# A change to a kernel

A Trainium2 kernel in Tile for eight cores. Each change is traced through the code before it is run; then its result is given, and at the end why.

## The inputs

From the reference program:

~~~python
kernel_name = 'mk_seq_postln_d1_jaxref_r4_91a93c'
~~~

The reference program's inputs, by name, type and shape, before any split over the cores:

~~~text
L0_attn_x: bfloat16 [16, 512, 256]
L0_attn_Wq: bfloat16 [256, 256]
L0_attn_Wk: bfloat16 [256, 256]
L0_attn_Wv: bfloat16 [256, 256]
L0_attn_gq: bfloat16 [16]
L0_attn_gk: bfloat16 [16]
L0_attn_Wo: bfloat16 [256, 256]
L0_attn_bo: bfloat16 [256]
L0_attn_ln_w: bfloat16 [256]
L0_attn_ln_b: bfloat16 [256]
L0_ffn_ln_gamma: bfloat16 [256]
L0_ffn_ln_beta: bfloat16 [256]
L0_ffn_mu: bfloat16 [256, 16, 16]
L0_ffn_scale: bfloat16 [1]
L0_ffn_w1: bfloat16 [16, 256, 64]
L0_ffn_b1: bfloat16 [16, 64]
L0_ffn_w2: bfloat16 [16, 64, 256]
L0_ffn_b2: bfloat16 [16, 256]
~~~

## The kernel

This version passes the check below.

~~~python
import contextlib
import numpy as np
import ml_dtypes
from concourse import mybir, bass
from concourse.libnrt import get_dma_mask_from_physical, PhysicalAddress, logical_to_physical_core_id
A = mybir.ActivationFunctionType
O = mybir.AluOpType
X = mybir.AxisListType.X
BF = mybir.dt.bfloat16
F32 = mybir.dt.float32
THRESH = 0.29514
SHARP = 15.0
EPS = 1e-5
def input_shard_spec():
    return {"L0_attn_x": (("core_a", "core_b", "hbm"), None, None)}
T_HI = float(np.float32(THRESH).astype(ml_dtypes.bfloat16))
T_LO = THRESH - T_HI
def _consts():
    p = np.arange(128)
    a = np.zeros((128, 262), np.float32)
    a[:, 0:128] = np.eye(128)
    a[:, 128:256] = (p[:, None] // 16 == p[None, :] // 16)
    for q in range(2):
        mine = (p // 16) % 2 == q
        a[:, 256 + q] = mine
        a[:, 258 + q] = ~mine & (p % 16 < 2)
        a[:, 260 + q] = np.where(mine, 0.0, np.where(p % 16 == 0, -T_HI, np.where(p % 16 == 1, -T_LO, 0.0)))
    b = np.zeros((128, 768), np.float32)
    s = np.arange(256)
    b[0:8, 0:256] = (p[0:8, None] == s[None, :] // 32)
    b[0:16, 256:512] = (p[0:16, None] == s[None, :] // 16)
    b[0:16, 512:640] = (p[0:16, None] == p[None, :] % 16)
    r = p
    head = 4 * ((r % 32) // 16) + r // 32
    b[:, 640:768] = (p[:, None] // 16 == head[None, :])
    return a.astype(ml_dtypes.bfloat16), b.astype(ml_dtypes.bfloat16)
class Counted:
    def __init__(self, eng):
        self.eng, self.cols = eng, 0
    def matmul(self, out, lhsT, rhs, **kw):
        self.cols += int(np.prod(rhs.shape[1:]))
        return self.eng.matmul(out, lhsT=lhsT, rhs=rhs, **kw)
    def transpose(self, out, in_, ident):
        self.cols += 128
        return self.eng.transpose(out, in_, ident)
def kernel(tc, ins, outs):
    nc = tc.nc
    I = {k.replace("L0_", ""): v for k, v in ins.items()}
    out = outs[0]
    x = I["attn_x"]
    V, S, G = nc.vector, nc.scalar, nc.gpsimd
    T = Counted(nc.tensor)
    ET_ = mybir.EngineType
    with contextlib.ExitStack() as es:
        cp = es.enter_context(tc.tile_pool(name="const", bufs=1))
        wk = es.enter_context(tc.tile_pool(name="work", bufs=2))
        ps = es.enter_context(tc.tile_pool(name="psum", bufs=1, space=bass.MemoryType.PSUM))
        es.enter_context(tc.manual_schedule(engines={ET_.Activation, ET_.PE}))
        banks = {"sc": [ps.tile([128, 1024], F32, name=f"sc{i}") for i in range(2)],
                 "av": [ps.tile([128, 512], F32, name=f"av{i}") for i in range(2)],
                 "mi": [ps.tile([128, 512], F32, name=f"mi{i}") for i in range(2)]}
        turn = {k: 0 for k in banks}
        def psum(kind, shape, dt):
            t = banks[kind][turn[kind] % 2]
            turn[kind] += 1
            n = int(np.prod(shape[1:]))
            ap = t[:] if dt == F32 else t[:].bitcast(dt)
            ap = ap[0:shape[0], 0:n]
            if len(shape) == 3:
                ap = ap.rearrange("p (a b) -> p a b", a=shape[1])
            elif len(shape) == 4:
                ap = ap.rearrange("p (a b c) -> p a b c", a=shape[1], b=shape[2])
            return ap
        def misc(shape, dt=F32):
            return psum("mi", shape, dt)
        def avt(shape, dt=F32):
            return psum("av", shape, dt)
        def big(shape, dt=F32):
            return psum("sc", shape, dt)
        ca, cb = _consts()
        ctab = nc.inline_tensor(ca)
        ctab2 = nc.inline_tensor(cb)
        xt = [cp.tile([128, 4, 256], BF, name=f"x{b}") for b in range(2)]
        xTt = [cp.tile([128, 2, 512], BF, name=f"xT{b}") for b in range(2)]
        xr = [x[b].rearrange("(c p) d -> p c d", p=128) for b in range(2)]
        ct = cp.tile([128, 262], BF, name="ct")
        cu = cp.tile([128, 768], BF, name="cu")
        wqk = cp.tile([128, 2, 512], BF, name="wqk")
        wv = cp.tile([128, 2, 256], BF, name="wv")
        wo = cp.tile([128, 2, 256], BF, name="wo")
        cols = cp.tile([128, 4], BF, name="cols")
        g16 = cp.tile([16, 2], BF, name="g16")
        nc.sync.dma_start(out=xt[0][:, 0:2, :], in_=xr[0][:, 0:2, :])
        S.dma_start(out=ct[:], in_=ctab[:, :])
        nc.sync.dma_start(out=wqk[:, :, 0:256], in_=I["attn_Wq"].rearrange("(k p) n -> p k n", p=128))
        S.dma_start(out=wqk[:, :, 256:512], in_=I["attn_Wk"].rearrange("(k p) n -> p k n", p=128))
        S.preload_act_table_set("natural_log_exp_and_others")
        with nc.allow_non_contiguous_dma(reason="small columns"):
            G.dma_start(out=cols[:, 0:2], in_=I["attn_ln_w"].rearrange("(k p) -> p k", p=128))
            G.dma_start(out=cols[:, 2:4], in_=I["attn_ln_b"].rearrange("(k p) -> p k", p=128))
            G.dma_start(out=g16[:, 0:1], in_=I["attn_gq"].rearrange("(p o) -> p o", o=1))
            G.dma_start(out=g16[:, 1:2], in_=I["attn_gk"].rearrange("(p o) -> p o", o=1))
        nc.sync.dma_start(out=xt[0][:, 2:4, :], in_=xr[0][:, 2:4, :])
        nc.sync.dma_start_transpose(out=xTt[0][:], in_=x[0])
        nc.sync.dma_start(out=wv[:], in_=I["attn_Wv"].rearrange("(k p) n -> p k n", p=128))
        nc.sync.dma_start(out=cu[:], in_=ctab2[:, :])
        nc.sync.dma_start(out=xt[1][:], in_=xr[1])
        nc.sync.dma_start_transpose(out=xTt[1][:], in_=x[1])
        wor = I["attn_Wo"].rearrange("(g q c d) n -> c q d g n", g=2, q=2, c=4, d=16)
        for c in range(4):
            for q in range(2):
                nc.sync.dma_start(out=wo[32 * c + 16 * q:32 * c + 16 * q + 16], in_=wor[c, q])
        rows = cp.tile([128, 3, 256], BF, name="rows")
        for i, k in enumerate(("attn_bo", "ffn_ln_gamma", "ffn_ln_beta")):
            nc.sync.dma_start(out=rows[:, i, :], in_=I[k].rearrange("(o d) -> o d", o=1).to_broadcast([128, 256]))
        scl = cp.tile([128, 1], BF, name="scl")
        nc.sync.dma_start(out=scl[:], in_=I["ffn_scale"].rearrange("(o d) -> o d", o=1).to_broadcast([128, 1]))
        mu = cp.tile([128, 2, 256], BF, name="mu")
        nc.sync.dma_start(out=mu[:], in_=I["ffn_mu"].rearrange("(k p) e s -> p k (e s)", p=128))
        w1 = cp.tile([128, 2, 16, 64], BF, name="w1")
        for k in range(2):
            nc.sync.dma_start(out=w1[:, k], in_=I["ffn_w1"].rearrange("e (k p) h -> k p e h", p=128)[k])
        w2 = cp.tile([128, 8, 256], BF, name="w2")
        nc.sync.dma_start(out=w2[:], in_=I["ffn_w2"].rearrange("(q two) h d -> (two h) q d", two=2))
        b1 = cp.tile([8, 128], BF, name="b1")
        nc.sync.dma_start(out=b1[:], in_=I["ffn_b1"].rearrange("(q two) h -> q (two h)", two=2))
        b2 = cp.tile([16, 256], BF, name="b2")
        nc.sync.dma_start(out=b2[:], in_=I["ffn_b2"][:, :])
        ident = ct[:, 0:128]
        bd = ct[:, 128:256]
        sel8 = cu[0:8, 0:256]
        sel16 = cu[0:16, 256:512]
        epst = cp.tile([128, 1], F32, name="epst")
        V.memset(epst[:], EPS)
        ones = cp.tile([128, 128], BF, name="ones")
        V.memset(ones[:], 1.0)
        mk = cp.tile([128, 6], F32, name="mk")
        V.tensor_copy(mk[:], ct[:, 256:262])
        colf = cp.tile([128, 4], F32, name="colf")
        mhalf = cp.tile([128, 8], F32, name="mhalf")
        G.memset(mhalf[:], -0.5)
        onesf = cp.tile([128, 128], F32, name="onesf")
        G.memset(onesf[:], 1.0)
        every, vpad, hbd = [], [], []
        U32 = mybir.dt.uint32
        I32 = mybir.dt.int32
        for b in range(2):
            vp = cp.tile([128, 4, 2, 256], BF, name=f"vpad{b}")
            G.memset(vp[:].bitcast(U32), 0)
            vpad.append(vp)
        for b in range(2):
            h_ = cp.tile([128, 8, 32], BF, name=f"hbd{b}")
            G.memset(h_[:].bitcast(U32), 0)
            hbd.append(h_)
        for b in range(2):
            every.append(cp.tile([128, 7, 1024], BF, name=f"every{b}"))
        qT = [[cp.tile([128, 2, 512], BF, name=f"qT{b}{p}") for p in range(2)] for b in range(2)]
        kT = [[cp.tile([128, 2, 512], BF, name=f"kT{b}{p}") for p in range(2)] for b in range(2)]
        gs = [cp.tile([128, 2, 512], BF, name=f"gs{b}") for b in range(2)]
        xb = [cp.tile([128, 4, 256], F32, name=f"xb{b}") for b in range(2)]
        gqm = [cp.tile([128, 128], BF, name=f"gqm{p}") for p in range(2)]
        gkm = [cp.tile([128, 8], BF, name=f"gkm{p}") for p in range(2)]
        mus = cp.tile([128, 2, 256], BF, name="mus")
        wvp = cp.tile([128, 2, 256], BF, name="wvp")
        for k in range(2):
            for g in range(2):
                G.tensor_copy(wvp[:, k, 128 * g:128 * g + 128].rearrange("p (c q d) -> p q c d", c=4, q=2),
                              wv[:, k, 128 * g:128 * g + 128].rearrange("p (q c d) -> p q c d", c=4, q=2))
        sclf = cp.tile([128, 1], F32, name="sclf")
        st = [dict() for _ in range(2)]
        def newton(dst, src, n, pool=False):
            y = dst
            t = wk.tile([128, n], F32, name=f"nt{n}")
            V.tensor_scalar(y.bitcast(I32), src.bitcast(I32), 1, None, O.arith_shift_right)
            V.tensor_scalar(y.bitcast(I32), y.bitcast(I32), -1, 0x5F3759DF, O.mult, O.add)
            for _ in range(3):
                if pool:
                    G.tensor_tensor(t[:], y, y, O.mult)
                    G.tensor_tensor(t[:], t[:], src, O.mult)
                    G.tensor_scalar(t[:], t[:], -0.5, 1.5, O.mult, O.add)
                    G.tensor_tensor(y, t[:], y, O.mult)
                else:
                    V.tensor_tensor(t[:], y, y, O.mult)
                    V.scalar_tensor_tensor(t[:], t[:], -0.5, src, O.mult, O.mult)
                    V.scalar_tensor_tensor(y, t[:], 1.5, y, O.add, O.mult)
        def h16(ap):
            return ap.rearrange("p (h d) -> p h d", d=16)
        def prologue0():
            stats = cp.tile([128, 4, 6], F32, name="stats0")
            mv = cp.tile([128, 4, 2], F32, name="mv0")
            lv = cp.tile([128, 4], F32, name="lv0")
            rs = cp.tile([128, 4], F32, name="rs0")
            xh = wk.tile([128, 4, 256], BF, name="xh0", tag="t_xh", bufs=1)
            xnT = wk.tile([128, 2, 512], BF, name="xnT0", tag="t_xnT", bufs=1)
            sq = wk.tile([128, 4, 512], F32, name="sq0", tag="t_sq", bufs=1)
            ss = cp.tile([128, 128], F32, name="ss0")
            rn = cp.tile([128, 128], F32, name="rn0")
            qkh = wk.tile([128, 4, 512], BF, name="qkh0", tag="t_qkh", bufs=1)
            pqs = []
            def lnorm(h):
                for c in (2 * h, 2 * h + 1):
                    V.bn_stats(stats[:, c, :], xt[0][:, c, :])
                    V.bn_aggr(mv[:, c, :], stats[:, c, :])
                s2 = slice(2 * h, 2 * h + 2)
                S.activation(lv[:, s2], mv[:, s2, 1], A.Ln, bias=epst[:])
                S.activation(rs[:, s2], lv[:, s2], A.Exp, scale=-0.5)
                if h == 0:
                    V.tensor_copy(colf[:], cols[:])
            def project(h):
                for c in (2 * h, 2 * h + 1):
                    V.tensor_scalar(xh[:, c, :], xt[0][:, c, :], mv[:, c, 0:1], rs[:, c:c + 1], O.subtract, O.mult)
                for k in range(2):
                    tn = misc([128, 256], BF)
                    for ci in range(2):
                        T.transpose(tn[:, ci * 128:(ci + 1) * 128], xh[:, 2 * h + ci, k * 128:(k + 1) * 128], ident)
                    dst = xnT[:, k, h * 256:(h + 1) * 256]
                    if k == 0:
                        V.tensor_scalar(dst, tn[:], colf[:, 0:1], colf[:, 2:3], O.mult, O.add)
                    else:
                        S.activation(dst, tn[:], A.Identity, scale=colf[:, 1:2], bias=colf[:, 3:4])
                for ci in range(2):
                    c = 2 * h + ci
                    pq = (avt if h == 0 else misc)([128, 512])
                    for k in range(2):
                        T.matmul(pq[:], lhsT=xnT[:, k, c * 128:(c + 1) * 128], rhs=wqk[:, k, :], start=k == 0, stop=k == 1)
                    S.activation(sq[:, c, :], pq[:], A.Square)
                    pqs.append(pq)
            def norm(h):
                for c in (2 * h, 2 * h + 1):
                    V.tensor_reduce(ss[:, c * 32:(c + 1) * 32], h16(sq[:, c, :]), X, O.add)
                sl = slice(64 * h, 64 * h + 64)
                V.tensor_scalar_max(ss[:, sl], ss[:, sl], 1e-24)
                if h == 0:
                    S.activation(rn[:, sl], ss[:, sl], A.Ln)
                    S.activation(rn[:, sl], rn[:, sl], A.Exp, scale=-0.5)
                    S.preload_act_table(A.Sigmoid)
                else:
                    newton(rn[:, sl], ss[:, sl], 64)
                for ci in range(2):
                    c = 2 * h + ci
                    V.tensor_tensor(h16(qkh[:, c, :]), h16(pqs[2 * h + ci][:]),
                                    rn[:, c * 32:(c + 1) * 32].unsqueeze(2).to_broadcast([128, 32, 16]), O.mult)
            def back(h):
                if h == 0:
                    tq, tk = big([128, 2, 256], BF), big([128, 2, 256], BF)
                else:
                    tq, tk = avt([128, 2, 256], BF), avt([128, 2, 256], BF)
                for g in range(2):
                    for ci in range(2):
                        T.transpose(tq[:, g, ci * 128:(ci + 1) * 128], qkh[:, 2 * h + ci, g * 128:(g + 1) * 128], ident)
                    for ci in range(2):
                        T.transpose(tk[:, g, ci * 128:(ci + 1) * 128], qkh[:, 2 * h + ci, 256 + g * 128:256 + (g + 1) * 128], ident)
                yield
                for g in range(2):
                    for p in range(2):
                        dk = kT[0][p][:, g, h * 256:(h + 1) * 256]
                        V.tensor_scalar(dk, tk[:, g, :], mk[:, p:p + 1], mk[:, 4 + p:5 + p], O.mult, O.add)
                    for p in range(2):
                        dq = qT[0][p][:, g, h * 256:(h + 1) * 256]
                        if h == 0:
                            S.activation(dq, tq[:, g, :], A.Identity, scale=mk[:, p:p + 1], bias=mk[:, 2 + p:3 + p])
                        else:
                            V.tensor_scalar(dq, tq[:, g, :], mk[:, p:p + 1], mk[:, 2 + p:3 + p], O.mult, O.add)
            return lnorm, project, norm, back
        def gate_consts():
            pg = avt([128, 2])
            T.matmul(pg[:], lhsT=cu[0:16, 512:640], rhs=g16[:], start=True, stop=True)
            gc = cp.tile([128, 2], F32, name="gc")
            V.tensor_copy(gc[:], pg[:])
            for p in range(2):
                gm = cp.tile([128, 2], F32, name=f"gm{p}")
                V.tensor_scalar(gm[:], gc[:], mk[:, p:p + 1], None, O.mult)
                V.tensor_scalar(gqm[p][:], cu[:, 640:768], gm[:, 0:1], None, O.mult)
                V.tensor_scalar(gkm[p][:], cu[:, 640:768].rearrange("p (h d) -> p h d", d=16)[:, :, 0], gm[:, 1:2], None, O.mult)
        def values(b):
            for c2 in range(2):
                pg = misc([128, 2, 2, 8])
                for c in range(2):
                    cc = c2 * 2 + c
                    for g in range(2):
                        for p in range(2):
                            T.matmul(pg[:, c, g, :], lhsT=kT[b][p][:, g, cc * 128:(cc + 1) * 128], rhs=gkm[p][:], start=p == 0, stop=p == 1)
                gk = wk.tile([128, 2, 16], F32, name="gk")
                V.tensor_copy(gk[:], pg.rearrange("p c g h -> p c (g h)"))
                pv = misc([128, 2, 256])
                for c in range(2):
                    cc = c2 * 2 + c
                    for k in range(2):
                        T.matmul(pv[:, c, :], lhsT=xTt[b][:, k, cc * 128:(cc + 1) * 128], rhs=wvp[:, k, :], start=k == 0, stop=k == 1)
                for q in range(2):
                    dst = vpad[b][:, c2 * 2:c2 * 2 + 2, q, :].rearrange("p c (h q d) -> p c h q d", q=2, d=16)[:, :, :, q, :]
                    sv = pv.rearrange("p c (h q d) -> p c h q d", q=2, d=16)[:, :, :, q, :]
                    sg = gk[:].rearrange("p c (h q) -> p c h q", q=2)[:, :, :, q].unsqueeze(3).to_broadcast([128, 2, 8, 16])
                    V.tensor_tensor(dst, sv, sg, O.mult)
                yield
        def gates(b):
            for g in range(2):
                pg = misc([128, 512])
                for p in range(2):
                    T.matmul(pg[:], lhsT=gqm[p][:], rhs=qT[b][p][:, g, :], start=p == 0, stop=p == 1)
                V.tensor_copy(gs[b][:, g, :], pg[:])
                yield
            for c in range(4):
                G.tensor_tensor(xb[b][:, c, :], xt[b][:, c, :], rows[:, 0, :], O.add)
        def prologue1():
            b = 1
            stats = cp.tile([128, 4, 6], F32, name="stats1")
            mv = cp.tile([128, 4, 2], F32, name="mv1")
            ve = cp.tile([128, 4], F32, name="ve1")
            rs = cp.tile([128, 4], F32, name="rs1")
            xh = wk.tile([128, 4, 256], BF, name="xh1", tag="t_xh", bufs=1)
            xhT = cp.tile([128, 4, 2, 128], BF, name="xhT1")
            xnT = wk.tile([128, 2, 512], BF, name="xnT1", tag="t_xnT", bufs=1)
            for c in range(4):
                V.bn_stats(stats[:, c, :], xt[b][:, c, :])
                V.bn_aggr(mv[:, c, :], stats[:, c, :])
            V.tensor_scalar(ve[:], mv[:, :, 1], EPS, None, O.add)
            G.tensor_tensor(rs[:], ve[:], mhalf[:, 0:4], O.pow)
            yield
            for c in range(4):
                V.tensor_scalar(xh[:, c, :], xt[b][:, c, :], mv[:, c, 0:1], rs[:, c:c + 1], O.subtract, O.mult)
            nc.sync.dma_start_transpose(out=xhT[:].rearrange("p c k t -> p (c k) t"), in_=xh[:].rearrange("p c d -> p (c d)"))
            yield
            for k in range(2):
                V.tensor_scalar(xnT[:, k, :].rearrange("p (c t) -> p c t", c=4), xhT[:, :, k, :], colf[:, k:k + 1], colf[:, 2 + k:3 + k], O.mult, O.add)
            ss = cp.tile([128, 128], F32, name="ss1")
            rn = cp.tile([128, 128], F32, name="rn1")
            qr = wk.tile([128, 4, 512], F32, name="qr1", tag="t_sq", bufs=1)
            qkh = wk.tile([128, 4, 512], BF, name="qkh1", tag="t_qkh", bufs=1)
            qkT = cp.tile([128, 4, 4, 128], BF, name="qkT1")
            for c in range(4):
                pq = misc([128, 512])
                for k in range(2):
                    T.matmul(pq[:], lhsT=xnT[:, k, c * 128:(c + 1) * 128], rhs=wqk[:, k, :], start=k == 0, stop=k == 1)
                V.tensor_copy(qr[:, c, :], pq[:])
                sq = wk.tile([128, 512], BF, name="sq1")
                G.tensor_tensor(sq[:], qr[:, c, :], qr[:, c, :], O.mult)
                V.tensor_reduce(ss[:, c * 32:(c + 1) * 32], h16(sq[:]), X, O.add)
                yield
            for h in range(2):
                hs = slice(64 * h, 64 * h + 64)
                V.tensor_scalar_max(ss[:, hs], ss[:, hs], 1e-24)
                newton(rn[:, hs], ss[:, hs], 64, True)
                for c in (2 * h, 2 * h + 1):
                    V.tensor_tensor(h16(qkh[:, c, :]), h16(qr[:, c, :]),
                                    rn[:, c * 32:(c + 1) * 32].unsqueeze(2).to_broadcast([128, 32, 16]), O.mult)
                cs = slice(2 * h, 2 * h + 2)
                nc.sync.dma_start_transpose(out=qkT[:, cs].rearrange("p c k t -> p (c k) t"), in_=qkh[:, cs, :].rearrange("p c d -> p (c d)"))
                for p in range(2):
                    for (dst, off, cc) in ((kT, 2, 4), (qT, 0, 2)):
                        eng = G if p == 0 else V
                        eng.tensor_scalar(dst[b][p][:, :, 256 * h:256 * h + 256].rearrange("p g (c t) -> p c g t", c=2), qkT[:, cs, off:off + 2, :], mk[:, p:p + 1], mk[:, cc + p:cc + p + 1], O.mult, O.add)
            yield
        avs = {}
        def scores(b, th, g, s, jp):
            t0 = th * 256
            sc = big([128, 2, 2, 256])
            for par in range(2):
                for jj in range(2):
                    j = jp * 2 + jj
                    T.matmul(sc[:, jj, par, :], lhsT=kT[b][par][32 * j:32 * j + 32, g, s * 128:(s + 1) * 128],
                             rhs=qT[b][par][32 * j:32 * j + 32, g, t0:t0 + 256], start=True, stop=True, tile_position=(32 * j, 0))
            rt = wk.tile([128, 2, 2, 256], BF, name="rt", tag="rt", bufs=14)
            S.activation(rt[:], sc[:], A.Sigmoid, scale=SHARP)
            return rt
        def gather(b, th, g, s, jp, rt):
            key = (b, th, g)
            if key not in avs:
                avs[key] = [avt([128, 512]), 0]
            av, n = avs[key]
            av = av[:, 0:256]
            for jj in range(2):
                for par in range(2):
                    c = 2 * jj + par
                    T.matmul(av[32 * c:32 * c + 32, :], lhsT=vpad[b][:, s, jp, g * 128 + 32 * c:g * 128 + 32 * c + 32],
                             rhs=rt[:, jj, par, :], start=n == 0, stop=n == 7, tile_position=(0, 32 * c))
            avs[key][1] = n + 1
            if n == 7:
                if g == 0:
                    st[b][f"coll{th}"] = cp.tile([128, 2, 256], BF, name=f"coll{b}{th}")
                V.tensor_tensor(st[b][f"coll{th}"][:, g, :], av[:], gs[b][:, g, th * 256:th * 256 + 256], O.mult)
        def post(b, th, tail=False):
            d = st[b]
            if th == 0:
                d["x1"] = cp.tile([128, 4, 256], F32, name=f"x1{b}")
                d["xn"] = cp.tile([128, 4, 256], BF, name=f"xn{b}")
                d["xuT"] = cp.tile([128, 2, 512], BF, name=f"xuT{b}")
            coll = d[f"coll{th}"]
            xu = wk.tile([128, 2, 256], BF, name="xu")
            for cc in range(2):
                c = th * 2 + cc
                py = misc([128, 256])
                for g in range(2):
                    T.matmul(py[:], lhsT=coll[:, g, cc * 128:(cc + 1) * 128], rhs=wo[:, g, :], start=g == 0, stop=g == 1)
                z = wk.tile([128, 256], F32, name="z")
                V.tensor_tensor(z[:], py[:], xb[b][:, c, :], O.add)
                stt = wk.tile([128, 6], F32, name="stt")
                mv = wk.tile([128, 2], F32, name="mvz")
                V.bn_stats(stt[:], z[:])
                V.bn_aggr(mv[:], stt[:])
                vv = wk.tile([128, 2], F32, name="vv")
                V.tensor_scalar(vv[:, 0:1], mv[:, 1:2], EPS, None, O.add)
                V.tensor_scalar(vv[:, 1:2], mv[:, 1:2], 1.0 + EPS, EPS * EPS, O.mult, O.add)
                rr = wk.tile([128, 2], F32, name="rr")
                G.tensor_tensor(rr[:], vv[:], mhalf[:, 0:2], O.pow)
                xg = wk.tile([128, 256], F32, name="xg")
                V.scalar_tensor_tensor(xg[:], z[:], mv[:, 0:1], rows[:, 1, :], O.subtract, O.mult)
                xn = d["xn"][:, c, :]
                V.scalar_tensor_tensor(xn, xg[:], rr[:, 1:2], rows[:, 2, :], O.mult, O.add)
                junk = wk.tile([128, 256], F32, name="junk")
                sq = wk.tile([128, 1], F32, name="sqs")
                if tail:
                    S.activation(junk[:], xn, A.Square, accum_out=sq[:])
                else:
                    V.scalar_tensor_tensor(junk[:], xn, 1.0, xn, O.mult, O.mult, accum_out=sq[:])
                V.tensor_scalar_max(sq[:], sq[:], 1e-24)
                rn = wk.tile([128, 1], F32, name="rn2")
                G.tensor_tensor(rn[:], sq[:], mhalf[:, 0:1], O.pow)
                V.tensor_scalar(xu[:, cc, :], xn, rn[:], None, O.mult)
                G.tensor_scalar(d["x1"][:, c, :], z[:], mv[:, 0:1], rr[:, 0:1], O.subtract, O.mult)
                yield
            d["xu"] = xu
        def post_t(b, th, dma=False):
            d = st[b]
            xu = d["xu"]
            if not dma:
                tp = misc([128, 2, 256], BF)
                for k in range(2):
                    for cc in range(2):
                        T.transpose(tp[:, k, cc * 128:(cc + 1) * 128], xu[:, cc, k * 128:(k + 1) * 128], ident)
                V.tensor_copy(d["xuT"][:, :, th * 256:th * 256 + 256], tp[:])
            else:
                for cc in range(2):
                    c = th * 2 + cc
                    nc.sync.dma_start_transpose(out=d["xuT"][:, :, c * 128:(c + 1) * 128], in_=xu[:, cc, :])
        def prep_mu():
            V.tensor_copy(sclf[:], scl[:])
            m2 = wk.tile([128, 2, 256], BF, name="m2")
            G.tensor_tensor(m2[:], mu[:], mu[:], O.mult)
            pn = misc([128, 2])
            for sh in range(2):
                for k in range(2):
                    T.matmul(pn[:, sh:sh + 1], lhsT=m2[:, k, sh * 128:(sh + 1) * 128], rhs=ones[:, 0:1], start=k == 0, stop=k == 1)
            nm = wk.tile([128, 2], F32, name="nm")
            V.tensor_scalar_max(nm[:], pn[:], 1e-24)
            rm = wk.tile([128, 2], F32, name="rm")
            G.tensor_tensor(rm[:], nm[:], mhalf[:, 0:2], O.pow)
            V.tensor_scalar(rm[:], rm[:], sclf[:], None, O.mult)
            yield
            dg = wk.tile([128, 2, 128], F32, name="dgm")
            pr = misc([128, 256])
            for sh in range(2):
                V.tensor_scalar(dg[:, sh, :], ident, rm[:, sh:sh + 1], None, O.mult)
                T.matmul(pr[:, sh * 128:(sh + 1) * 128], lhsT=onesf[:], rhs=dg[:, sh, :], start=True, stop=True)
            for k in range(2):
                V.tensor_tensor(mus[:, k, :], mu[:, k, :], pr[:], O.mult)
            for q in range(8):
                G.tensor_scalar(w2[:, q, :], w2[:, q, :], 0.5, None, O.mult)
            yield
        def logT(dst, b, sh, stop=True):
            for k in range(2):
                T.matmul(dst, lhsT=mus[:, k, sh * 128:(sh + 1) * 128], rhs=st[b]["xuT"][:, k, :], start=k == 0, stop=stop and k == 1)
        def ffn_a(b, tail=False):
            d = st[b]
            xuT = d["xuT"]
            nr = wk.tile([128, 4], F32, name="nr")
            d["dr"] = dr = wk.tile([128, 4, 128], BF, name="dr")
            d["ncx"] = ncx = wk.tile([128, 2], F32, name="ncx")
            if tail:
                d["LT"] = LT = big([128, 2, 512])
                for sh in range(2):
                    logT(LT[:, sh, :], b, sh)
                V.tensor_reduce(ncx[:], LT[:], X, O.max, negate=True)
            else:
                for sh in range(2):
                    LT = misc([128, 512])
                    logT(LT[:], b, sh)
                    V.tensor_reduce(ncx[:, sh:sh + 1], LT[:], X, O.max, negate=True)
                    yield
            for c2 in range(2):
                L = misc([128, 2, 256])
                for c in range(2):
                    for k in range(2):
                        T.matmul(L[:, c, :], lhsT=xuT[:, k, (c2 * 2 + c) * 128:(c2 * 2 + c + 1) * 128], rhs=mus[:, k, :], start=k == 0, stop=k == 1)
                V.tensor_reduce(nr[:, c2 * 2:c2 * 2 + 2], L[:], X, O.max, negate=True)
                for c in range(2):
                    V.tensor_scalar(dr[:, c2 * 2 + c, :], ident, nr[:, c2 * 2 + c:c2 * 2 + c + 1], None, O.mult)
                yield
        def exp_mm(b, tail=False):
            d = st[b]
            if tail:
                LT = [d["LT"][:, 0, :], d["LT"][:, 1, :]]
            else:
                LT = []
                for sh in range(2):
                    t = misc([128, 512])
                    logT(t[:], b, sh)
                    LT.append(t[:])
            L2 = big([128, 2, 512])
            for sh in range(2):
                logT(L2[:, sh, :], b, sh, stop=False)
                T.matmul(L2[:, sh, :], lhsT=ones[:], rhs=d["dr"][:].rearrange("p c n -> p (c n)"), start=False, stop=True)
            d["LTs"], d["L2"] = LT, L2
        def exps(b):
            d = st[b]
            LT, L2 = d["LTs"], d["L2"]
            d["ET"] = wk.tile([128, 2, 512], BF, name="ET", bufs=1)
            d["CT"] = wk.tile([128, 2, 512], BF, name="CT", bufs=1)
            d["den"] = wk.tile([128, 2], F32, name="den")
            S.preload_act_table(A.Exp)
            for sh in range(2):
                S.activation(d["ET"][:, sh, :], LT[sh], A.Exp, bias=d["ncx"][:, sh:sh + 1], accum_out=d["den"][:, sh:sh + 1])
            S.activation(d["CT"][:], L2[:], A.Exp)
            S.preload_act_table(A.Sigmoid)
        def ffn_b(b, tail=False):
            d = st[b]
            ET, CT, den, xn = d["ET"], d["CT"], d["den"], d["xn"]
            rd = wk.tile([128, 2], F32, name="rd")
            E = wk.tile([128, 2, 4, 128], BF, name="E", bufs=1)
            V.reciprocal(rd[:], den[:])
            for sh in range(2):
                V.tensor_scalar(ET[:, sh, :], ET[:, sh, :], rd[:, sh:sh + 1], None, O.mult)
                if tail:
                    te = misc([128, 4, 128], BF)
                    for c in range(4):
                        T.transpose(te[:, c, :], ET[:, sh, c * 128:(c + 1) * 128], ident)
                    if sh == 0:
                        V.tensor_copy(E[:, sh], te[:])
                    else:
                        S.copy(E[:, sh], te[:])
            if not tail:
                nc.sync.dma_start_transpose(out=E[:].rearrange("p a c t -> p (a c) t"), in_=ET[:].rearrange("p a n -> p (a n)"))
            yield
            sT = wk.tile([128, 2, 256], BF, name="sT")
            for k in range(2):
                pst = misc([128, 256])
                for c in range(4):
                    T.matmul(pst[:].rearrange("p (a s) -> p a s", a=2), lhsT=xn[:, c, k * 128:(k + 1) * 128], rhs=E[:, :, c, :], start=c == 0, stop=c == 3)
                if tail and k == 1:
                    S.copy(sT[:, k, :], pst[:])
                else:
                    V.tensor_copy(sT[:, k, :], pst[:])
            yield
            hp = misc([128, 8, 32])
            T.matmul(hp[:].rearrange("p a b -> p (a b)"), lhsT=b1[:], rhs=sel8, start=True, stop=False, skip_group_check=True)
            for q in range(8):
                for k in range(2):
                    T.matmul(hp[:, q, :], lhsT=w1[:, k, 2 * q:2 * q + 2, :].rearrange("p a b -> p (a b)"), rhs=sT[:, k, 32 * q:32 * q + 32], start=False, stop=k == 1, skip_group_check=True)
            d["hp"] = hp
            cs = misc([128, 4])
            for c in range(4):
                for sh in range(2):
                    T.matmul(cs[:, c:c + 1], lhsT=CT[:, sh, c * 128:(c + 1) * 128], rhs=ones[:, 0:1], start=sh == 0, stop=sh == 1)
            d["rc"] = wk.tile([128, 4], F32, name="rc")
            V.reciprocal(d["rc"][:], cs[:])
            yield
        def erf(b):
            d = st[b]
            d["er"] = wk.tile([128, 8, 32], F32, name="er")
            S.activation(d["er"][:], d["hp"][:], A.Erf, scale=float(1.0 / np.sqrt(2.0)))
        def ffn_c(b, tail=False):
            d = st[b]
            er, hp, CT, rc, x1 = d["er"], d["hp"], d["CT"], d["rc"], d["x1"]
            for i in range(2):
                V.scalar_tensor_tensor(hbd[b][64 * i:64 * i + 64, :, 16 * i:16 * i + 16], er[64 * i:64 * i + 64, :, 16 * i:16 * i + 16], 1.0,
                                       hp[64 * i:64 * i + 64, :, 16 * i:16 * i + 16], O.add, O.mult)
            so = misc([128, 2, 256])
            for sh in range(2):
                T.matmul(so[:, sh, :], lhsT=sel16[:, sh * 128:(sh + 1) * 128], rhs=b2[:], start=sh == 0, stop=False, skip_group_check=True)
            for q in range(8):
                r = 32 * (q % 4)
                T.matmul(so[r:r + 32, q // 4, :], lhsT=hbd[b][:, q, :], rhs=w2[:, q, :], start=False, stop=True, skip_group_check=True, tile_position=(0, r))
            sos = wk.tile([128, 2, 256], BF, name="sos")
            V.tensor_copy(sos[:], so[:])
            yield
            d["fin"] = fin = cp.tile([128, 4, 256], BF, name=f"fin{b}")
            for c in range(4):
                po = avt([128, 256]) if tail and c % 2 else misc([128, 256])
                for sh in range(2):
                    T.matmul(po[:], lhsT=CT[:, sh, c * 128:(c + 1) * 128], rhs=sos[:, sh, :], start=sh == 0, stop=sh == 1)
                z = wk.tile([128, 256], F32, name="z2")
                V.scalar_tensor_tensor(z[:], po[:], rc[:, c:c + 1], x1[:, c, :], O.mult, O.add)
                stt = wk.tile([128, 6], F32, name="stt2")
                mv = wk.tile([128, 2], F32, name="mvz2")
                V.bn_stats(stt[:], z[:])
                V.bn_aggr(mv[:], stt[:])
                vv = wk.tile([128, 1], F32, name="vv2")
                V.tensor_scalar(vv[:], mv[:, 1:2], EPS, None, O.add)
                rr = wk.tile([128, 1], F32, name="rr2")
                G.tensor_tensor(rr[:], vv[:], mhalf[:, 0:1], O.pow)
                V.tensor_scalar(fin[:, c, :], z[:], mv[:, 0:1], rr[:], O.subtract, O.mult)
                yield
        def send(cc_, b, slot, c0, c1):
            fin = st[b]["fin"]
            for arm in tc.SwitchCoreId([ET_.Pool], n=128):
                r = arm.logical % 8
                if r == 0:
                    if slot == 0:
                        cc_.wait_entry_barrier(synchronizes=[every[b][:]])
                    cc_.wait_inc(cc_.sems[slot], 80, acquire=[every[b][:, :, c0 * 256:c1 * 256]])
                    continue
                dst = PhysicalAddress.from_phys(logical_to_physical_core_id(arm.logical - r))
                m = get_dma_mask_from_physical(int(arm) % 128, dst.phys)
                cc_.remote_dma(every[b][:, r - 1, c0 * 256:c1 * 256], fin[:, c0:c1, :].rearrange("p c d -> p (c d)"),
                               remote_sem=cc_.sems[slot], pid=dst.pnc, routing_id=dst.rid, dma_engine_mask=m)
        def store(b, c0, c1):
            fin = st[b]["fin"]
            nc.sync.dma_start(out=out[b].rearrange("(c p) d -> p c d", p=128)[:, c0:c1, :], in_=fin[:, c0:c1, :])
            for r in range(1, 8):
                nc.sync.dma_start(out=out[2 * r + b].rearrange("(c p) d -> p c d", p=128)[:, c0:c1, :],
                                  in_=every[b][:, r - 1, c0 * 256:c1 * 256].rearrange("p (c d) -> p c d", d=256))
        def run(gen):
            for _ in gen:
                pass
        warm = cp.tile([128, 512], BF, name="warm")
        V.memset(warm[:].bitcast(U32), 0)
        wp = big([128, 2, 512])
        for i in range(9):
            T.matmul(wp[:, i % 2, :], lhsT=warm[:, 0:128], rhs=warm[:], start=True, stop=True)
        lnorm, project, norm, back = prologue0()
        lnorm(0)
        lnorm(1)
        project(0)
        project(1)
        order = []
        for b in range(2):
            order += [(b, 0, g, s, jp) for g in range(2) for s in range(2) for jp in range(2)]
            order += [(b, 0, g, s, jp) for g in range(2) for s in range(2, 4) for jp in range(2)]
            order += [(b, 1, g, s, jp) for g in range(2) for s in range(4) for jp in range(2)]
        rts, done = {}, [0]
        def sc_(i):
            if i < 64:
                rts[i] = scores(*order[i])
        def av_(hi):
            while done[0] < min(hi, 64):
                gather(*order[done[0]], rts.pop(done[0]))
                done[0] += 1
        def nothing():
            pass
        def nx(gen):
            next(gen, None)
        def spin(n, dst=None):
            for _ in range(n):
                nc.tensor.matmul(dst, lhsT=warm[:, 0:128], rhs=warm[:, 0:256], start=False, stop=True, skip_group_check=True)
        for i in range(14):
            T.matmul(wp[:, i % 2, :], lhsT=warm[:, 0:128], rhs=warm[:], start=True, stop=True)
        norm(0)
        b0 = back(0)
        nx(b0)
        nx(b0)
        sc_(0)
        norm(1)
        plan = {}
        def at(slot, fn, *args):
            plan.setdefault(slot, []).append((fn, args))
        p1, v0, v1, ga0, ga1, pm = prologue1(), values(0), values(1), gates(0), gates(1), prep_mu()
        bk = back(1)
        po = {(b, th): post(b, th, (b, th) == (1, 1)) for b in range(2) for th in range(2)}
        fa = [ffn_a(0), ffn_a(1, True)]
        fb = [ffn_b(0), ffn_b(1, True)]
        fc = [ffn_c(0), ffn_c(1, True)]
        at(0, gate_consts)
        at(2, nx, bk)
        at(2, nx, bk)
        at(7, nx, v0)
        at(9, nx, v0)
        at(11, nx, ga0)
        at(12, nx, ga0)
        at(12, nx, ga0)
        at(8, nx, p1)
        at(8, nx, p1)
        for i in (13, 14, 15, 16, 17):
            at(i, nx, p1)
        at(18, nx, pm)
        at(20, nx, pm)
        at(21, nx, po[0, 0])
        at(22, nx, po[0, 0])
        at(22, nx, po[0, 0])
        at(23, post_t, 0, 0, True)
        at(28, nx, v1)
        at(30, nx, v1)
        for i in (31, 32, 32):
            at(i, nx, ga1)
        at(35, nx, po[0, 1])
        at(36, nx, po[0, 1])
        at(36, nx, po[0, 1])
        at(42, post_t, 0, 1)
        for i in (43, 44, 45, 46, 46):
            at(i, nx, fa[0])
        at(48, exp_mm, 0)
        at(48, exps, 0)
        at(48, nx, fb[0])
        at(52, nx, po[1, 0])
        at(53, nx, po[1, 0])
        at(53, nx, po[1, 0])
        at(54, post_t, 1, 0, True)
        at(55, nx, fb[0])
        at(57, nx, fb[0])
        at(58, erf, 0)
        at(60, nx, fc[0])
        for i in (62, 63, 63, 63):
            at(i, nx, fc[0])
        for i in range(64):
            early = []
            for fn, args in early:
                fn(*args)
            sc_(i + 1)
            if i == 8:
                for b in range(2):
                    G.memset(every[b][:].bitcast(U32), 0)
            T.cols = 0
            for fn, args in plan.get(i, []):
                fn(*args)
            if i >= 10 and i % 2 == 0:
                av_(min(i, 2 * (i - 9)))
            key = order[done[0] - 1][:3] if done[0] else None
            if key and avs[key][1] < 8 and T.cols < 400:
                spin(2 if T.cols < 200 else 1, avs[key][0][:, 256:512])
            elif i < 6:
                spin(3, banks["av"][1][:, 256:512])
        with tc.collective(replica_groups=[list(range(8))], shared_outs=[every[0][:]], sems=1) as cc_:
            send(cc_, 0, 0, 0, 4)
        store(0, 0, 4)
        av_(64)
        run(po[1, 1])
        post_t(1, 1)
        run(fa[1])
        exp_mm(1, True)
        exps(1)
        run(fb[1])
        erf(1)
        run(fc[1])
        with tc.collective(replica_groups=[list(range(8))], shared_outs=[every[1][:]], sems=2, stream="late") as cc_:
            send(cc_, 1, 0, 0, 2)
            send(cc_, 1, 1, 2, 4)
        store(1, 0, 2)
        store(1, 2, 4)
~~~

## The check

Each version is built for the chip and then run in the instruction-level simulator with its race detector on. The run must end, and the outputs must be finite and agree with the reference within bounds. A version can fail by a data race, a semaphore race, a deadlock, NaN or inf, wrong values, a read of memory that it has not written, or a refusal by the build. The simulator fills memory that was never written with NaN and refuses most reads of bytes that still belong to an earlier tile. Tile gives a tile its slot at its first write; tiles of one tag take their slots in the order in which the code first writes them, while other ready work may be reordered; a deadlock over slots is found when the kernel is built.

## Change 1, to the kernel above

~~~diff
--- before.py
+++ after.py
@@ -28,7 +28,7 @@
     b = np.zeros((128, 768), np.float32)
     s = np.arange(256)
     b[0:8, 0:256] = (p[0:8, None] == s[None, :] // 32)
-    b[0:16, 256:512] = (p[0:16, None] == s[None, :] // 16)
+    b[0:16, 256:512] = 2.0 * (p[0:16, None] == s[None, :] // 16)
     b[0:16, 512:640] = (p[0:16, None] == p[None, :] % 16)
     r = p
     head = 4 * ((r % 32) // 16) + r // 32
@@ -126,6 +126,11 @@
         nc.sync.dma_start(out=b1[:], in_=I["ffn_b1"].rearrange("(q two) h -> q (two h)", two=2))
         b2 = cp.tile([16, 256], BF, name="b2")
         nc.sync.dma_start(out=b2[:], in_=I["ffn_b2"][:, :])
+        ztab = nc.inline_tensor(np.zeros((128, 1024), ml_dtypes.bfloat16))
+        every = [cp.tile([128, 7, 1024], BF, name=f"every{b}") for b in range(2)]
+        for b in range(2):
+            for r in range(7):
+                nc.sync.dma_start(out=every[b][:, r, :], in_=ztab[:, :])
         ident = ct[:, 0:128]
         bd = ct[:, 128:256]
         sel8 = cu[0:8, 0:256]
@@ -141,7 +146,7 @@
         G.memset(mhalf[:], -0.5)
         onesf = cp.tile([128, 128], F32, name="onesf")
         G.memset(onesf[:], 1.0)
-        every, vpad, hbd = [], [], []
+        vpad, hbd = [], []
         U32 = mybir.dt.uint32
         I32 = mybir.dt.int32
         for b in range(2):
@@ -152,8 +157,6 @@
             h_ = cp.tile([128, 8, 32], BF, name=f"hbd{b}")
             G.memset(h_[:].bitcast(U32), 0)
             hbd.append(h_)
-        for b in range(2):
-            every.append(cp.tile([128, 7, 1024], BF, name=f"every{b}"))
         qT = [[cp.tile([128, 2, 512], BF, name=f"qT{b}{p}") for p in range(2)] for b in range(2)]
         kT = [[cp.tile([128, 2, 512], BF, name=f"kT{b}{p}") for p in range(2)] for b in range(2)]
         gs = [cp.tile([128, 2, 512], BF, name=f"gs{b}") for b in range(2)]
@@ -318,11 +321,11 @@
             G.tensor_tensor(rs[:], ve[:], mhalf[:, 0:4], O.pow)
             yield
             for c in range(4):
-                V.tensor_scalar(xh[:, c, :], xt[b][:, c, :], mv[:, c, 0:1], rs[:, c:c + 1], O.subtract, O.mult)
+                G.tensor_scalar(xh[:, c, :], xt[b][:, c, :], mv[:, c, 0:1], rs[:, c:c + 1], O.subtract, O.mult)
             nc.sync.dma_start_transpose(out=xhT[:].rearrange("p c k t -> p (c k) t"), in_=xh[:].rearrange("p c d -> p (c d)"))
             yield
             for k in range(2):
-                V.tensor_scalar(xnT[:, k, :].rearrange("p (c t) -> p c t", c=4), xhT[:, :, k, :], colf[:, k:k + 1], colf[:, 2 + k:3 + k], O.mult, O.add)
+                G.tensor_scalar(xnT[:, k, :].rearrange("p (c t) -> p c t", c=4), xhT[:, :, k, :], colf[:, k:k + 1], colf[:, 2 + k:3 + k], O.mult, O.add)
             ss = cp.tile([128, 128], F32, name="ss1")
             rn = cp.tile([128, 128], F32, name="rn1")
             qr = wk.tile([128, 4, 512], F32, name="qr1", tag="t_sq", bufs=1)
@@ -454,8 +457,6 @@
                 T.matmul(pr[:, sh * 128:(sh + 1) * 128], lhsT=onesf[:], rhs=dg[:, sh, :], start=True, stop=True)
             for k in range(2):
                 V.tensor_tensor(mus[:, k, :], mu[:, k, :], pr[:], O.mult)
-            for q in range(8):
-                G.tensor_scalar(w2[:, q, :], w2[:, q, :], 0.5, None, O.mult)
             yield
         def logT(dst, b, sh, stop=True):
             for k in range(2):
@@ -571,7 +572,7 @@
                 r = 32 * (q % 4)
                 T.matmul(so[r:r + 32, q // 4, :], lhsT=hbd[b][:, q, :], rhs=w2[:, q, :], start=False, stop=True, skip_group_check=True, tile_position=(0, r))
             sos = wk.tile([128, 2, 256], BF, name="sos")
-            V.tensor_copy(sos[:], so[:])
+            V.tensor_scalar(sos[:], so[:], 0.5, None, O.mult)
             yield
             d["fin"] = fin = cp.tile([128, 4, 256], BF, name=f"fin{b}")
             for c in range(4):
@@ -612,6 +613,8 @@
         def run(gen):
             for _ in gen:
                 pass
+        def nx(gen):
+            next(gen, None)
         warm = cp.tile([128, 512], BF, name="warm")
         V.memset(warm[:].bitcast(U32), 0)
         wp = big([128, 2, 512])
@@ -637,12 +640,13 @@
                 done[0] += 1
         def nothing():
             pass
-        def nx(gen):
-            next(gen, None)
         def spin(n, dst=None):
             for _ in range(n):
                 nc.tensor.matmul(dst, lhsT=warm[:, 0:128], rhs=warm[:, 0:256], start=False, stop=True, skip_group_check=True)
-        for i in range(14):
+        p1 = prologue1()
+        nx(p1)
+        nx(p1)
+        for i in range(20):
             T.matmul(wp[:, i % 2, :], lhsT=warm[:, 0:128], rhs=warm[:], start=True, stop=True)
         norm(0)
         b0 = back(0)
@@ -653,70 +657,65 @@
         plan = {}
         def at(slot, fn, *args):
             plan.setdefault(slot, []).append((fn, args))
-        p1, v0, v1, ga0, ga1, pm = prologue1(), values(0), values(1), gates(0), gates(1), prep_mu()
+        v0, v1, ga0, ga1, pm = values(0), values(1), gates(0), gates(1), prep_mu()
         bk = back(1)
         po = {(b, th): post(b, th, (b, th) == (1, 1)) for b in range(2) for th in range(2)}
         fa = [ffn_a(0), ffn_a(1, True)]
         fb = [ffn_b(0), ffn_b(1, True)]
         fc = [ffn_c(0), ffn_c(1, True)]
         at(0, gate_consts)
-        at(2, nx, bk)
-        at(2, nx, bk)
-        at(7, nx, v0)
-        at(9, nx, v0)
-        at(11, nx, ga0)
-        at(12, nx, ga0)
-        at(12, nx, ga0)
-        at(8, nx, p1)
-        at(8, nx, p1)
-        for i in (13, 14, 15, 16, 17):
+        at(5, nx, bk)
+        at(5, nx, bk)
+        for i in (8, 9, 10, 11, 12):
             at(i, nx, p1)
-        at(18, nx, pm)
-        at(20, nx, pm)
+        at(12, nx, v0)
+        at(13, nx, v0)
+        at(14, nx, ga0)
+        at(15, nx, ga0)
+        at(15, nx, ga0)
+        at(17, nx, pm)
+        at(19, nx, pm)
         at(21, nx, po[0, 0])
         at(22, nx, po[0, 0])
         at(22, nx, po[0, 0])
         at(23, post_t, 0, 0, True)
+        at(27, nx, v1)
         at(28, nx, v1)
-        at(30, nx, v1)
-        for i in (31, 32, 32):
+        for i in (29, 30, 30):
             at(i, nx, ga1)
         at(35, nx, po[0, 1])
         at(36, nx, po[0, 1])
         at(36, nx, po[0, 1])
-        at(42, post_t, 0, 1)
+        at(41, post_t, 0, 1)
         for i in (43, 44, 45, 46, 46):
             at(i, nx, fa[0])
         at(48, exp_mm, 0)
         at(48, exps, 0)
         at(48, nx, fb[0])
+        at(51, nx, po[1, 0])
         at(52, nx, po[1, 0])
-        at(53, nx, po[1, 0])
-        at(53, nx, po[1, 0])
-        at(54, post_t, 1, 0, True)
-        at(55, nx, fb[0])
-        at(57, nx, fb[0])
-        at(58, erf, 0)
-        at(60, nx, fc[0])
-        for i in (62, 63, 63, 63):
+        at(52, nx, po[1, 0])
+        at(53, post_t, 1, 0, True)
+        at(54, nx, fb[0])
+        at(56, nx, fb[0])
+        at(57, erf, 0)
+        at(59, nx, fc[0])
+        for i in (61, 62, 63, 63):
             at(i, nx, fc[0])
         for i in range(64):
             early = []
             for fn, args in early:
                 fn(*args)
             sc_(i + 1)
-            if i == 8:
-                for b in range(2):
-                    G.memset(every[b][:].bitcast(U32), 0)
             T.cols = 0
             for fn, args in plan.get(i, []):
                 fn(*args)
-            if i >= 10 and i % 2 == 0:
-                av_(min(i, 2 * (i - 9)))
+            if i >= 14 and i % 2 == 0:
+                av_(min(i, 4 * (i - 13)))
             key = order[done[0] - 1][:3] if done[0] else None
-            if key and avs[key][1] < 8 and T.cols < 400:
-                spin(2 if T.cols < 200 else 1, avs[key][0][:, 256:512])
-            elif i < 6:
+            if key and avs[key][1] < 8 and T.cols < 500:
+                spin(2 if T.cols < 250 else 1, avs[key][0][:, 256:512])
+            elif i < 5:
                 spin(3, banks["av"][1][:, 256:512])
         with tc.collective(replica_groups=[list(range(8))], shared_outs=[every[0][:]], sems=1) as cc_:
             send(cc_, 0, 0, 0, 4)
~~~

### Trace

1. The diff in order.
 - Constant table: `b[0:16, 256:512]`, the slice `sel16`, becomes 2.0 instead of 1.0.
 - `every[0..1]` is created earlier and zeroed by 14 SP DMAs from a zero table. The Pool memsets at `i == 8` go.
 - `prologue1`: the `xh1` and `xnT1` writes move from V to G.
 - `prep_mu` no longer halves `w2`; `ffn_c` evacuates `so` with a factor 0.5.
 - `nx` is defined earlier, and the first two trips of `p1` precede `norm(0)` (tags t_xh, t_xnT).
 - Warm matmuls go from 14 to 20, plan slots are renumbered, and gathers start at `i >= 14` (tag rt, 14 buffers). The spin limits change.

2. Does the scaling still give the same number? `so` starts as `sel16.T @ b2` = 2·b2 and adds (1+erf)·h·w2 with unhalved `w2`. The evacuation `V.tensor_scalar(sos[:], so[:], 0.5, None, O.mult)` gives b2 + 0.5·(1+erf)·h·w2, as before. `sel16` has one reader, in `ffn_c`, and both batches go through it. The operand is one PSUM input with SBUF bf16 output, which V may do.

3. Is `every` fully written? Each DMA covers `every[b][:, r, :]`, [128,1024], for r = 0..6, so all 7×1024 columns are covered. Sources and destinations are both bf16 with contiguous rows. `store` reads `every[b][:, r - 1, ...]` for r = 1..7, all inside.

4. Could a zero DMA land after a remote write? The Trainium skill's DMA page says only the full completion semaphore shows that data landed; queue order does not. The consumer on core 0 is `cc_.wait_entry_barrier(synchronizes=[every[b][:]])`, which names the whole tile, and `shared_outs` names it too. Tile's access history holds the 14 DMA writes, so the barrier depends on their completion rather than on Pool order. The barrier's body is not printed. The other cores' `store` reads are ordinary tracked reads of the same tile.

5. G operands: `G.tensor_scalar(xh..., mv[:, c, 0:1], rs[:, c:c + 1], O.subtract, O.mult)` has SBUF tensors and two fp32 pointer scalars, the form `d["x1"]` already uses on Pool. `xnT1` takes `colf` pointers, also fp32 in SBUF. No PSUM operand reaches Pool. `rs` is Pool-written and read by Pool per partition on the same core; Tile tracks it in any case. `colf` is written in `lnorm(0)`, `mhalf` at setup.

6. Single-buffer tags with the early `p1`. `xh1` reuses the slot of `xh0`, whose last readers are the transposes of `project(1)`, already issued. The first two trips write no xnT, sq or qkh. At slot 8 `xnT1` needs the `project` matmuls done, and `qr1` needs the reduces of `norm(1)` done; both come earlier. `qkh1` is written at slot 12, after the `back(1)` transposes at slot 5. No release lies behind its waiter. The early trips take no "mi" bank, so `pqs[2]` and `pqs[3]` survive until `norm(1)`.

7. Trip counts. `p1` has 7 yields: 2 early, then slots 8 to 12, so qT[1] and kT[1] are finished long before `sc_(32)` at i=31. `fa[0]` still gets 5 trips, `fb[0]` 3 (48, 54, 56), `fc[0]` 5 (59, 61, 62, 63, 63), so all four `fin` chunks are written. `po[0,0]`, `po[0,1]`, `po[1,0]` get 3 each, and the third sets `d["xu"]` before the matching `post_t`.

8. Is `back(1)` at slot 5 early enough? Index 8 is the first score with s = 2, issued by `sc_(8)` at i=7. `values(0)` at 12 and 13 reads all of kT[0], and the first gather is at 14. Both are after slot 5.

9. "av" banks: `project(0)` takes 0,1; `gate_consts` 0; `back(1)` tq 1, tk 0; the first gather group takes 1, the second 0. Spins for i < 5 add zeros to bank 1 columns 256:512, where the `pq` matmul set bits; `norm(0)` has read that data in program order. The first gather's `start=n == 0` clears the bits in each quadrant, and later spins touch only 256:512, so sums in 0:256 are kept.

10. The rt tag. At i=13 `sc_(14)` takes the fifteenth tile, and at i=14 `sc_(15)` the sixteenth, both before gather 0. With 14 buffers, is this a slot deadlock? The sigmoid of 14 on ACT waits for rt 0, released by gather 0 on PE. PE must reach gather 0 first: scores 14 writes sc tile A after sigmoid 12; scores 15 writes tile B after sigmoid 13. Both sigmoids have slots (indices 12 and 13). Neither waits for sigmoid 14.

11. The other PE work before gather 0, from slot 8 on, is `p1` at 8 to 11, `v0` at 12 and 13 and `ga0` at 14. Their "mi" banks are evacuated by V, and none of that depends on ACT after sigmoid 13. So PE runs gathers 0 to 3 (`min(14, 4)`), freeing rt 0 to 3, and sigmoids 14 and 15 proceed. Scores 16 needs sigmoid 14, but it sits behind those gathers in PE order. At i=16, 18 scores minus 4 gathers is 14, within the slots. The cycle does not close if the fixed order is kept per engine; were it one joint order over ACT and PE, sigmoid 14 would block gather 0. That internal is not printed.

12. Gathers against producers. i=16 reaches index 11, ending group (0,0,0), whose `coll0` product reads `gs[0][:, 0, :]`, written at slot 14. i=18 reaches 17; index 15 reads g=1, written at slot 15. `post(0,0)` at 21 finds coll0 complete. For b=1, index 47 is gathered at i=48, before `po[1,0]` at 51. `v1` (27, 28) and `ga1` (29, 30) precede index 32, gathered at i=34.

13. hp: slot 56 writes it in one "mi" bank and `cs` takes the other. Slot 57 reads it with `erf`, and 59 reads it in `ffn_c` before `so` takes that bank again. No slot between 56 and 59 allocates "mi". The data stays intact.

14. Weighing: no certain fault appears. The riskiest new access is the fifteenth and sixteenth rt tile ahead of the first gather. It closes because `sc = big([128, 2, 2, 256])` alternates two tiles, so scores 15 waits only for sigmoid 13 and PE reaches the gathers. The second risk is the zero DMAs, closed by `shared_outs`, which names the whole tile. The forecast is a pass, with deadlock as the residual risk.

Verdict before the run: it passes the check (chance of passing: 73 in 100).

### Result

The version passed the check.

## Why change 1 passed

A near version read memory that it had not written, or went out of bounds:

~~~text
concourse.bass_interp.WorkerFailure: Worker process crashed during simulation: 1 (exit code 1), 2 (exit code 1), 3 (exit code 1), 4 (exit code 1), 5 (exit code 1), 6 (exit code 1), 7 (exit code 1), 8 (exit code 1)
Worker 1 raised RuntimeError: Attempt to read data for sbuf tensor coll00_711 (id: 113) accessed memory that's uninitialized
(The other workers' errors are in this exception's `raised`, and on stderr.)
~~~

From that version to this one:

~~~diff
--- before.py
+++ after.py
@@ -676,8 +676,8 @@
         at(17, nx, pm)
         at(19, nx, pm)
-        at(20, nx, po[0, 0])
         at(21, nx, po[0, 0])
-        at(21, nx, po[0, 0])
-        at(22, post_t, 0, 0, True)
+        at(22, nx, po[0, 0])
+        at(22, nx, po[0, 0])
+        at(23, post_t, 0, 0, True)
         at(27, nx, v1)
         at(28, nx, v1)
@@ -712,5 +712,5 @@
                 fn(*args)
             if i >= 14 and i % 2 == 0:
-                av_(min(i, 2 * (i - 12)))
+                av_(min(i, 4 * (i - 13)))
             key = order[done[0] - 1][:3] if done[0] else None
             if key and avs[key][1] < 8 and T.cols < 500:
~~~

The weak place is `coll00`. `gather` makes it when the g = 0 group ends and writes the g = 1 half only when index 15 is gathered, while `post` reads both halves in `lhsT=coll[:, g, cc * 128:(cc + 1) * 128]`. Tile can order a read only behind a write already issued, so the code's issue order decides. Within a trip, the plan entries run before `av_`.

The near version gathered `2 * (i - 12)`: 4, 8 and 12 after i = 14, 16 and 18. Its `at(20, nx, po[0, 0])` then ran with 12 gathers done. Index 11 had filled g = 0, but indices 12 to 15 were still to come, so the matmul for g = 1 read bytes with no write issued. The message names `coll00_711` as uninitialized.

Here `av_(min(i, 4 * (i - 13)))` gives 4, 12, 18 and 20 after i = 14, 16, 18 and 20. Index 15 is gathered at i = 18, and `at(21, nx, po[0, 0])` follows it. By count either of the diff's two hunks alone would do: the slower gathers reach 16 at i = 20, and the faster ones reach 18 at i = 18. Neither mixture was run. The rule comes from the code together with the message.

On a chip. No chip run of this version is shown, and a pass in the simulator leaves that open.

The trace in hindsight. The forecast was right. Step 12 decided it: it places index 11 at i = 16, index 15 at i = 18 and `post(0,0)` at 21, which recounts correctly and is exactly what the near version lacked. Step 14 ranked the `rt` slots as the riskiest access; the near run broke at `coll00` instead, a place step 12 had already closed. The pass settles the doubt left in step 11: with 14 `rt` buffers and gathers starting at i = 14, the build found no slot cycle. It also settles for the simulator step 4's zero DMAs, where the step rested on the unprinted body of `wait_entry_barrier`.

To carry over. When gathers and their consumer are both moved in a hand-written slot plan, count the gathers issued before the consumer's slot, with plan entries run ahead of that trip's `av_`, and check that every half of the tile it reads has been written.
